# A change to a kernel

A Trainium2 kernel in Tile for eight cores. Each change is traced through the code before it is run; then its result is given, and at the end why.

## The inputs

From the reference program:

~~~python
kernel_name = 'mk_adj_preln_d2_adj_64_eb52b3'
_drawn_inputs = setup_float32
def setup_float32(seed: int = 0):
    np.random.seed(seed)
    _w = jnp.asarray
    def _rec_inputs():
        import jax
        import jax.numpy as jnp
        _gk = jax.random.key(0)
        x = -0.006082 + 1.001 * jax.random.normal(jax.random.fold_in(_gk, 1), (128, 128, 64), jnp.float32)
        _a = jax.random.bernoulli(jax.random.fold_in(_gk, 2), 0.0625, (128, 128, 128))
        _a = jnp.logical_or(_a, jnp.swapaxes(_a, -1, -2))
        _a = jnp.logical_or(_a, jnp.eye(128, dtype=bool))
        _af = _a.astype(jnp.float32)
        _af = _af * jax.random.uniform(jax.random.fold_in(_gk, 3), (128, 128, 128), jnp.float32, 0.05, 4.42607)
        adj = _af
        return x, adj
    x, adj = _rec_inputs()
    def _L0_gnn_setup():
        import jax, jax.numpy as jnp
        import numpy as np
        key = jax.random.key(0)
        ks = jax.random.split(key, 6)
        B, N, F, H, O = (2, 512, 64, 192, 64)
        x = jax.random.normal(ks[0], (B, N, F), dtype=jnp.float32)
        adj = jax.random.normal(ks[1], (B, N, N), dtype=jnp.float32)
        W1 = jax.random.normal(ks[2], (2 * F, H), dtype=jnp.float32) * (1.0 / np.sqrt(2 * F))
        b1 = jax.random.normal(ks[3], (H,), dtype=jnp.float32) * 0.02
        W2 = jax.random.normal(ks[4], (H, O), dtype=jnp.float32) * (1.0 / np.sqrt(H))
        b2 = jax.random.normal(ks[5], (O,), dtype=jnp.float32) * 0.02
        return {'x': x, 'adj': adj, 'W1': W1, 'b1': b1, 'W2': W2, 'b2': b2}
    _L0_gnn_all = _L0_gnn_setup()
    _L0_gnn_in = {k: v for k, v in _L0_gnn_all.items() if k in ('W1', 'b1', 'W2', 'b2', )}
    del _L0_gnn_all
    def _L1_gnn_setup():
        import jax, jax.numpy as jnp
        import numpy as np
        B, N, F_IN, F_OUT = (32, 2048, 64, 64)
        key = jax.random.key(0)
        k1, k2, k3 = jax.random.split(key, 3)
        vertices = jax.random.normal(k1, (B, N, F_IN), dtype=jnp.float32)
        g_mat = jax.random.uniform(k2, (B, N, N), dtype=jnp.float32)
        W = jax.random.normal(k3, (F_OUT, F_IN), dtype=jnp.float32) * (1.0 / np.sqrt(F_IN))
        return {'vertices': vertices, 'g_mat': g_mat, 'W': W}
    _L1_gnn_all = _L1_gnn_setup()
    _L1_gnn_in = {k: v for k, v in _L1_gnn_all.items() if k in ('W', )}
    del _L1_gnn_all
    return {
        "x": x,
        "adj": adj,
        "L0_gnn_W1": _L0_gnn_in["W1"],
        "L0_gnn_b1": _L0_gnn_in["b1"],
        "L0_gnn_W2": _L0_gnn_in["W2"],
        "L0_gnn_b2": _L0_gnn_in["b2"],
        "L1_gnn_W": _L1_gnn_in["W"],
    }
def setup_float32(seed=0):
    import zlib
    import numpy as np
    out = dict(_drawn_inputs(seed))
    spreads = {}
    factors = {}
    for name, (base, spread) in spreads.items():
        noise = np.random.default_rng([zlib.crc32(name.encode()), seed]).standard_normal(out[name].shape)
        drawn = base * np.exp(spread * noise) if base else spread * noise
        out[name] = jnp.asarray(drawn.astype(out[name].dtype))
    for name, factor in factors.items():
        out[name] = (out[name] * factor).astype(out[name].dtype)
    return out
def setup_inputs():
    return {k: jnp.asarray(v).astype(jnp.bfloat16) for k, v in setup_float32(0).items()}
~~~

## The kernel

This version passes the check below. Lines that stand in the diff are not repeated here, as marked.

~~~python
from contextlib import ExitStack
import concourse.bass as bass
from concourse import mybir
from concourse.masks import make_identity, make_upper_triangular
BF = mybir.dt.bfloat16
# ... lines 6 to 16 stand in the diff
def kernel(tc, ins, outs):
# ... lines 18 to 221 stand in the diff
~~~

## The check

Each version is built for the chip and then run in the instruction-level simulator with its race detector on. The run must end, and the outputs must be finite and agree with the reference within bounds. A version can fail by a data race, a semaphore race, a deadlock, NaN or inf, wrong values, a read of memory that it has not written, or a refusal by the build. The simulator fills memory that was never written with NaN and refuses most reads of bytes that still belong to an earlier tile. Tile gives a tile its slot at its first write; tiles of one tag take their slots in the order in which the code first writes them, while other ready work may be reordered; a deadlock over slots is found when the kernel is built. The race detector takes semaphore waits and drains, with what follows from them, as order. Queue order serves between TensorE's matmuls and transposes, except in the row-tile case below; on another engine it does not order a compute instruction's write after an earlier compute instruction's read, whatever the distance. It also counts as data races, when nothing orders them, two engines on one PSUM bank and 32-partition quadrant, reads included; two matmuls from different row tiles of one tiling mode into one bank and quadrant; and two Pool instructions in which different Q7 cores both read or both write the same 16 partitions, the cores being counted from each operand's start partition. A wait on an engine's compute instruction covers its earlier compute instructions. Most reads of SBUF or PSUM bytes last written under another tensor's name are refused, padding included.

## Change 1, to the kernel above

~~~diff
--- before.py
+++ after.py
@@ -6,11 +6,16 @@
 F32 = mybir.dt.float32
 ALU = mybir.AluOpType
 ACTF = mybir.ActivationFunctionType
+ENG = mybir.EngineType
 NG = 16
+NP = 8
 F = 64
 H = 192
-T0 = 34
-CHUNK = 8
+T0 = 19
+EB = 128
+NON = 512.0
+GROUPS = [[0], [1, 2], [3, 4], [5, 6], [7]]
+CHUNKS = [("A", 0, 8), ("B", 0, 8), ("X", 0, 8), ("A", 8, 8), ("B", 8, 8), ("X", 8, 8), ("L", 16, 3), ("X", 16, 3)]
 def input_shard_spec():
     s = ("core_a", "core_b", "hbm")
     return {"x": (s, None, None), "adj": (s, None, None)}
@@ -18,204 +23,509 @@
     nc = tc.nc
     x, adj, out = ins["x"], ins["adj"], outs[0]
     w1, b1, w2, b2, wl1 = (ins[k] for k in ("L0_gnn_W1", "L0_gnn_b1", "L0_gnn_W2", "L0_gnn_b2", "L1_gnn_W"))
+    mm = nc.tensor.matmul
+    kw = dict(skip_group_check=True)
+    act = nc.scalar.activation
+    dve, pool = nc.vector, nc.gpsimd
     with ExitStack() as es:
         cst = es.enter_context(tc.sbuf_pool(name="cst", bufs=1))
         wk = es.enter_context(tc.sbuf_pool(name="wk", bufs=2))
+        wk3 = es.enter_context(tc.sbuf_pool(name="wk3", bufs=3))
         ev = es.enter_context(tc.sbuf_pool(name="ev", bufs=3))
         pg = es.enter_context(tc.psum_pool(name="pg", bufs=2))
         pa = es.enter_context(tc.psum_pool(name="pa", bufs=2))
         pm = es.enter_context(tc.psum_pool(name="pm", bufs=2))
-        X = [cst.tile([128, 4, F], BF, name=f"X{q}") for q in range(4)]
-        A = [cst.tile([128, 4, 128], BF, name=f"A{q}") for q in range(4)]
-        for q in range(4):
-            (nc.scalar if q < 2 else nc.sync).dma_start(out=A[q][:], in_=adj[4 * q : 4 * q + 4].rearrange("g j k -> j g k"))
-            nc.sync.dma_start(out=X[q][:], in_=x[4 * q : 4 * q + 4].rearrange("g j f -> j g f"))
-        ident = cst.tile([128, 128], BF, name="ident")
-        make_identity(nc, ident[:])
-        tri = cst.tile([128, 128], BF, name="tri")
-        make_upper_triangular(nc, tri[:])
-        RC = cst.tile([128, 512], BF, name="RC")
-        nc.vector.memset(RC[:], 0.0)
-        W1a = cst.tile([128, H], BF, name="W1a")
-        W1b = cst.tile([128, H], BF, name="W1b")
+        A = cst.tile([128, NG, 128], BF, name="A")
+        X = cst.tile([128, NG, F], BF, name="X")
+        W1 = cst.tile([128, 2, H], BF, name="W1")
         W2t = cst.tile([128, F], BF, name="W2t")
-        W2s = cst.tile([64, F], BF, name="W2s")
         W2bd = cst.tile([128, 128], BF, name="W2bd")
         Wn = cst.tile([128, 128], BF, name="Wn")
         b2r = cst.tile([128, 2, F], BF, name="b2r")
         b1c = cst.tile([128, 2], BF, name="b1c")
-        nc.vector.memset(W2bd[:], 0.0)
-        nc.vector.memset(Wn[:], 0.0)
-        for p in (0, 64):
-            nc.gpsimd.dma_start(out=W1a[p : p + 64, :], in_=w1[0:64, :])
-            nc.gpsimd.dma_start(out=W1b[p : p + 64, :], in_=w1[64:128, :])
-            nc.gpsimd.dma_start(out=RC[p : p + 64, 3 * p : 3 * p + H], in_=w1[64:128, :])
-            nc.gpsimd.dma_start(out=W2bd[p : p + 64, p : p + 64], in_=w2[128:192, :])
-            nc.gpsimd.dma_start(out=Wn[p : p + 64, p : p + 64], in_=wl1[:, :])
-            nc.gpsimd.dma_start(out=b1c[p : p + 64, 1:2], in_=b1[128:192].unsqueeze(1))
-            nc.gpsimd.dma_start(out=b2r[:, p // 64, :], in_=b2[:].unsqueeze(0).broadcast_to([128, F]))
-        nc.gpsimd.dma_start(out=W2t[:], in_=w2[0:128, :])
-        nc.gpsimd.dma_start(out=W2s[:], in_=w2[128:192, :])
-        nc.gpsimd.dma_start(out=b1c[:, 0:1], in_=b1[0:128].unsqueeze(1))
+        RC = cst.tile([128, 384], BF, name="RC")
+        RA = cst.tile([128, 384], BF, name="RA")
+        VC = cst.tile([128, 128], BF, name="VC")
+        ident = cst.tile([128, 128], BF, name="ident")
+        tri = cst.tile([128, 128], BF, name="tri")
+        stri = cst.tile([128, 128], BF, name="stri")
+        trb = cst.tile([128, 128], BF, name="trb")
+        iot = cst.tile([128, EB], F32, name="iot")
+        iob = cst.tile([128, EB], F32, name="iob")
         b1f = cst.tile([128, 2], F32, name="b1f")
-        nc.vector.tensor_copy(b1f[:], b1c[:])
         epsc = cst.tile([128, 1], F32, name="epsc")
-        nc.vector.memset(epsc[:], 1e-5)
+        c512 = cst.tile([128, 1], F32, name="c512")
         o128 = cst.tile([128, 128], BF, name="o128")
-        nc.vector.memset(o128[:], 1.0 / 128.0)
         one = cst.tile([128, 1], BF, name="one")
-        nc.vector.memset(one[:], 1.0)
-        LA = cst.tile([128, 384], BF, name="LA")
-        nc.vector.memset(LA[:], 0.0)
-        for p in (0, 64):
-            nc.vector.tensor_tensor(LA[p : p + 64, 2 * p : 2 * p + 128], W1a[p : p + 64, 0:128], W1b[p : p + 64, 0:128], op=ALU.add)
-            nc.vector.tensor_tensor(LA[p : p + 64, 256 + p : 320 + p], W1a[p : p + 64, 128:192], W1b[p : p + 64, 128:192], op=ALU.add)
-        pw = pm.tile([128, 256], BF, name="pw", tag="mp")
-        nc.tensor.transpose(pw[:, 0:128], W1b[:, 0:128], ident[:])
-        nc.tensor.transpose(pw[0:64, 128:256], W1b[:, 128:192], ident[:])
+        S1 = cst.tile([128, H], BF, name="S1")
         W1bT = cst.tile([128, 256], BF, name="W1bT")
-        nc.vector.tensor_copy(W1bT[:, 0:128], pw[:, 0:128])
-        nc.vector.tensor_copy(W1bT[0:64, 128:256], pw[0:64, 128:256])
-        pv = pm.tile([128, F], F32, name="pv", tag="mp")
-        nc.tensor.matmul(pv[:], lhsT=W1bT[:, 0:128], rhs=W2t[:], start=True, stop=False)
-        nc.tensor.matmul(pv[:], lhsT=W1bT[0:64, 128:256], rhs=W2s[:], start=False, stop=True)
-        for p in (0, 64):
-            nc.vector.tensor_scalar(RC[p : p + 64, 384 + p : 448 + p], pv[p : p + 64, :], -1.0, None, op0=ALU.mult)
-        pwt = pm.tile([128, 128], BF, name="pwt", tag="mp")
-        nc.tensor.transpose(pwt[:], Wn[:], ident[:])
         WTbd = cst.tile([128, 128], BF, name="WTbd")
-        nc.vector.tensor_copy(WTbd[:], pwt[:])
-        adjT = [cst.tile([128, 512], BF, name=f"adjT{q}") for q in range(4)]
-        mkT = [cst.tile([128, 512], BF, name=f"mkT{q}") for q in range(4)]
-        rk = [cst.tile([128, 512], BF, name=f"rk{q}") for q in range(4)]
-        ne = [cst.tile([128, 4], F32, name=f"ne{q}") for q in range(4)]
-        hn = [cst.tile([128, 4, F], BF, name=f"hn{q}") for q in range(4)]
-        G = {}
+        XR = cst.tile([128, NG, F], F32, name="XR")
+        adjT = cst.tile([128, NG * 128], BF, name="adjT")
+        RK = cst.tile([128, NG * 128], BF, name="RK")
+        mks = cst.tile([128, NG * 128], BF, name="mks")
+        ne = cst.tile([128, NG], F32, name="ne")
+        offs = cst.tile([128, 2, NG], F32, name="offs")
+        E8 = [cst.tile([128, 8, 2, F], BF, name=f"E8_{p}") for p in range(NP)]
+        def adj_load(eng, a, b):
+            eng.dma_start(out=A[:, a:b, :], in_=adj[a:b].rearrange("g j k -> j g k"))
+        def x_load(eng, a, b):
+            eng.dma_start(out=X[:, a:b, :], in_=x[a:b].rearrange("g j f -> j g f"))
+        def gcols(g, n=1):
+            return slice(g * 128, (g + n) * 128)
         def layernorm_stats(xin, n, tag):
             st = wk.tile([128, n, 6], F32, name=f"st{tag}")
             mv = wk.tile([128, n, 2], F32, name=f"mv{tag}")
             for g in range(n):
-                nc.vector.bn_stats(out=st[:, g, :], in_=xin[:, g, :])
-                nc.vector.bn_aggr(out=mv[:, g, :], in_=st[:, g, :])
-            sd = wk.tile([128, n], F32, name=f"sd{tag}")
-            nc.scalar.activation(sd[:], mv[:, :, 1], ACTF.Sqrt, bias=epsc[:])
+                dve.bn_stats(out=st[:, g, :], in_=xin[:, g, :])
+                dve.bn_aggr(out=mv[:, g, :], in_=st[:, g, :])
             rs = wk.tile([128, n], F32, name=f"rs{tag}")
-            nc.vector.reciprocal(rs[:], sd[:])
+            act(rs[:], mv[:, :, 1], ACTF.Sqrt, bias=epsc[:])
+            dve.reciprocal(rs[:], rs[:])
             return mv, rs
-        def quad_prep(q):
-            pt = pm.tile([128, 512], BF, name="pt", tag="mp")
-            for g in range(4):
-                nc.tensor.transpose(pt[:, g * 128 : (g + 1) * 128], A[q][:, g, :], ident[:])
-            nc.scalar.activation(adjT[q][:], pt[:], ACTF.Copy)
-            nc.vector.tensor_scalar(mkT[q][:], adjT[q][:], 0.0, None, op0=ALU.is_gt)
-            pr = pm.tile([128, 512], F32, name="pr", tag="mp")
-            nc.tensor.matmul(pr[:], lhsT=tri[:], rhs=mkT[q][:], start=True, stop=True)
-            nc.vector.tensor_tensor(rk[q][:], pr[:], mkT[q][:], op=ALU.mult)
-            pd = pm.tile([128, 4], F32, name="pd", tag="mp")
-            for g in range(4):
-                nc.tensor.matmul(pd[:, g : g + 1], lhsT=mkT[q][:, g * 128 : (g + 1) * 128], rhs=one[:], start=(g == 0), stop=True, skip_group_check=True)
-            nc.vector.tensor_scalar(ne[q][:], pd[:], float(T0), float(-T0), op0=ALU.min, op1=ALU.add)
-            mv, rs = layernorm_stats(X[q], 4, "a")
-            xm = wk.tile([128, 4, F], F32, name="xm")
-            nc.gpsimd.tensor_tensor(xm[:], X[q][:], mv[:, :, 0:1].broadcast_to([128, 4, F]), op=ALU.subtract)
-            nc.gpsimd.tensor_tensor(hn[q][:], xm[:], rs[:].unsqueeze(2).broadcast_to([128, 4, F]), op=ALU.mult)
-        def quad_slots(q):
-            G[q] = wk.tile([128, T0, 512], BF, name="G")
-            for t in range(T0):
-                nc.vector.tensor_scalar(G[q][:, t, :], rk[q][:], float(t + 1), None, op0=ALU.is_equal)
-        def pair_prep(p):
-            q, o = p // 2, (p % 2) * 2
+        def ranks(grp):
+            g0, n = 2 * grp[0], 2 * len(grp)
+            c = gcols(g0, n)
+            yield "P"
+            pt = pm.tile([128, n * 128], BF, name="pt", tag="mp")
+            for g in range(n):
+                nc.tensor.transpose(pt[:, gcols(g)], A[:, g0 + g, :], ident[:])
+            yield "E"
+            act(adjT[:, c], pt[:], ACTF.Copy)
+            mk = wk.tile([128, n * 128], BF, name="mk")
+            dve.tensor_scalar(mk[:], adjT[:, c], 0.0, None, op0=ALU.is_gt)
+            yield "P"
+            pr = pm.tile([128, n * 128], F32, name="pr", tag="mp")
+            mm(pr[:], lhsT=trb[:], rhs=mk[:], start=True, stop=True)
+            yield "E"
+            act(RK[:, c], pr[:], ACTF.Identity, bias=c512[:])
+            dve.tensor_scalar(mks[:, c], RK[:, c], float(T0), None, op0=ALU.is_lt)
+            yield "P"
+            pd = pm.tile([128, 4 * n], F32, name="pd", tag="mp")
+            for g in range(n):
+                mm(pd[:, g : g + 1], lhsT=mk[:, gcols(g)], rhs=one[:], start=(g == 0), stop=True, **kw)
+            yield "E"
+            dve.tensor_scalar(ne[:, g0 : g0 + n], pd[:, 0:n], float(T0), float(-T0), op0=ALU.min, op1=ALU.add)
+            ov = wk.tile([128, n], BF, name="ov")
+            dve.tensor_scalar(ov[:], pd[:, 0:n], float(-T0), 0.0, op0=ALU.add, op1=ALU.max)
+            yield "P"
+            mm(pd[:, 2 * n : 3 * n], lhsT=stri[:], rhs=ov[:], start=False, stop=True, **kw)
+            mm(pd[:, 3 * n : 4 * n], lhsT=tri[:], rhs=ov[:], start=False, stop=True, **kw)
+            yield "E"
+            act(offs[:, :, g0 : g0 + n], pd[:, 2 * n : 4 * n].rearrange("p (a n) -> p a n", a=2), ACTF.Copy)
+        def overflow_edges(grp, lohi, res, pfx=""):
+            g0, n = 2 * grp[0], 2 * len(grp)
+            pl = cst if pfx else wk
+            yield "P"
+            pk = pm.tile([128, n * 128], BF, name="pk", tag="mp")
+            for g in range(n):
+                nc.tensor.transpose(pk[:, gcols(g)], RK[:, gcols(g0 + g)], ident[:])
+            yield "E"
+            rko = pl.tile([128, n, 128], BF, name=pfx + "rko")
+            jl = pl.tile([128, n, EB], BF, name=pfx + "jl")
+            J = pl.tile([128, n, EB], BF, name=pfx + "J")
+            for g in range(n):
+                lo, hi = lohi[:, 0, g0 + g : g0 + g + 1], lohi[:, 1, g0 + g : g0 + g + 1]
+                act(rko[:, g, :], pk[:, gcols(g)], ACTF.Identity, bias=lo)
+                pool.tensor_scalar(jl[:, g, :], iot[:], lo, None, op0=ALU.is_ge)
+                pool.tensor_scalar(J[:, g, :], iot[:], hi, None, op0=ALU.is_ge)
+            pool.tensor_tensor(J[:], J[:], jl[:], op=ALU.subtract)
+            yield "E"
+            yield "E"
+            yield "P"
+            pj = pm.tile([128, n * 128], BF, name="pj", tag="mp")
+            for g in range(n):
+                nc.tensor.transpose(pj[:, gcols(g)], J[:, g, :], ident[:])
+            yield "E"
+            JT = pl.tile([128, n, 128], BF, name=pfx + "JT")
+            act(JT[:].rearrange("p g j -> p (g j)"), pj[:], ACTF.Copy, scale=-1.0)
+            yield "P"
+            pq = pm.tile([128, n, EB], F32, name="pq", tag="mp")
+            for g in range(n):
+                mm(pq[:, g, :], lhsT=rko[:, g, :], rhs=J[:, g, :], start=True, stop=True, **kw)
+            yield "E"
+            K = pl.tile([128, n, EB], BF, name=pfx + "K")
+            dve.tensor_tensor(K[:], pq[:], iob[:].unsqueeze(1).broadcast_to([128, n, EB]), op=ALU.is_equal)
+            for i, p in enumerate(grp):
+                res[p] = (J, JT, K, 2 * i)
+        def nodes(p, res, pfx=""):
+            pl = cst if pfx else wk
+            yield "E"
+            xin = X[:, 2 * p : 2 * p + 2, :]
+            mv, rs = layernorm_stats(xin, 2, pfx + "a")
+            hn = wk.tile([128, 2, F], BF, name=pfx + "hn")
+            for g in range(2):
+                dve.tensor_scalar(hn[:, g, :], xin[:, g, :], mv[:, g, 0:1], rs[:, g : g + 1], op0=ALU.subtract, op1=ALU.mult)
+            if not pfx:
+                pool.tensor_copy(XR[:, 2 * p : 2 * p + 2, :], xin)
+            yield "P"
             ph = pm.tile([128, 128], BF, name="ph", tag="mp")
-            nc.tensor.transpose(ph[:], hn[q][:, o : o + 2, :].rearrange("p g f -> p (g f)"), ident[:])
-            hT = wk.tile([128, 128], BF, name="hT")
-            nc.vector.tensor_scalar(hT[:], ph[:], 0.0, None, op0=ALU.max)
-            pc = pm.tile([128, 512], F32, name="pc", tag="mp")
-            nc.tensor.matmul(pc[:], lhsT=hT[:], rhs=RC[:], start=True, stop=False, skip_group_check=True)
-            nc.tensor.matmul(pc[:, 384:512], lhsT=o128[:], rhs=b2r[:].rearrange("p a f -> p (a f)"), start=False, stop=True, skip_group_check=True)
-            C = wk.tile([128, 512], BF, name="C")
-            nc.scalar.activation(C[:], pc[:], ACTF.Copy)
+            nc.tensor.transpose(ph[:], hn[:].rearrange("p g f -> p (g f)"), ident[:])
+            yield "E"
+            hT = pl.tile([128, 128], BF, name=pfx + "hT")
+            dve.tensor_scalar(hT[:], ph[:], 0.0, None, op0=ALU.max)
+            yield "P"
+            pc = pm.tile([128, 384], F32, name="pc", tag="mp")
+            mm(pc[:], lhsT=hT[:], rhs=RC[:], start=True, stop=True)
+            yield "E"
+            C = pl.tile([128, 384], BF, name=pfx + "C")
+            act(C[:], pc[:], ACTF.Copy)
+            d = res.setdefault(p, {})
+            d["C"] = C
+            yield "P"
             pat = pm.tile([128, 384], F32, name="pat", tag="mp")
-            for i in range(3):
-                nc.tensor.matmul(pat[:, i * 128 : (i + 1) * 128], lhsT=LA[:, i * 128 : (i + 1) * 128], rhs=hT[:], start=True, stop=True, skip_group_check=True)
-            aT = wk.tile([128, 384], BF, name="aT")
-            nc.scalar.activation(aT[:, 0:256], pat[:, 0:256], ACTF.Identity, bias=b1f[:, 0:1])
-            nc.scalar.activation(aT[:, 256:384], pat[:, 256:384], ACTF.Identity, bias=b1f[:, 1:2])
-            ra = wk.tile([128, 384], BF, name="ra")
-            nc.vector.tensor_scalar(ra[:], aT[:], 0.0, None, op0=ALU.max)
-            return C, aT, ra
-        def pair_main(p, C, aT, ra):
-            q, o = p // 2, (p % 2) * 2
-            acc = pa.tile([128, 512], F32, name="acc")
-            mm = nc.tensor.matmul
-            kw = dict(skip_group_check=True)
-            for g in range(2):
-                mm(acc[:, g * F : (g + 1) * F], lhsT=mkT[q][:, (o + g) * 128 : (o + g + 1) * 128], rhs=C[:, 384 + g * F : 448 + g * F], start=(g == 0), stop=False, **kw)
-            mm(acc[:, 128:192], lhsT=ra[:, 0:128], rhs=W2t[:], start=False, stop=False, **kw)
-            mm(acc[:, 192:256], lhsT=ra[:, 128:256], rhs=W2t[:], start=False, stop=False, **kw)
-            mm(acc[:, 128:256], lhsT=ra[:, 256:384], rhs=W2bd[:], start=False, stop=True, **kw)
-            for t0 in range(0, T0, CHUNK):
-                n = min(CHUNK, T0 - t0)
-                for kind in range(3):
-                    gp = pg.tile([128, CHUNK, 128], F32, name="gp")
-                    for u in range(0, n, 4):
-                        m = min(4, n - u)
-                        def gsl(g):
-                            return G[q][:, t0 + u : t0 + u + m, (o + g) * 128 : (o + g + 1) * 128]
-                        if kind < 2:
-                            mm(gp[:, u : u + m, :], lhsT=C[:, kind * H : kind * H + 128], rhs=gsl(kind), start=True, stop=True, **kw)
+            mm(pat[:, 0:128], lhsT=RA[:, 0:128], rhs=hT[:], start=True, stop=True, **kw)
+            mm(pat[:, 128:256], lhsT=RA[:, H : H + 128], rhs=hT[:], start=True, stop=True, **kw)
+            for g in range(2):
+                mm(pat[64 * g : 64 * g + 64, 256:384], lhsT=RA[:, H * g + 128 : H * g + H], rhs=hT[:], start=True, stop=True, **kw)
+            yield "E"
+            aT = pl.tile([128, 384], BF, name=pfx + "aT")
+            act(aT[:, 0:256], pat[:, 0:256], ACTF.Identity, bias=b1f[:, 0:1])
+            act(aT[:, 256:384], pat[:, 256:384], ACTF.Identity, bias=b1f[:, 1:2])
+            ra = pl.tile([128, 384], BF, name=pfx + "ra")
+            pool.tensor_scalar(ra[:], aT[:], 0.0, None, op0=ALU.max)
+            d["aT"], d["ra"] = aT, ra
+            yield "P"
+            pan = pm.tile([128, 512], F32, name="pan", tag="mp")
+            mm(pan[:, 0:384], lhsT=hT[:], rhs=RA[:], start=True, stop=False, **kw)
+            mm(pan[:, 384:512], lhsT=hT[:], rhs=VC[:], start=False, stop=False, **kw)
+            mm(pan[:, 384:512], lhsT=o128[:], rhs=b2r[:].rearrange("p a f -> p (a f)"), start=False, stop=True, **kw)
+            yield "E"
+            AD = pl.tile([128, 512], BF, name=pfx + "AD")
+            act(AD[:], pan[:], ACTF.Copy)
+            d["AD"] = AD
+        def overflow_add(p, ovf, nd, acc, pfx=""):
+            J, JT, K, o = ovf[p]
+            C, aT, ra, AD = (nd[p][k] for k in ("C", "aT", "ra", "AD"))
+            pl = cst if pfx else wk
+            yield "P"
+            pe = pm.tile([128, 384], F32, name="pe", tag="mp")
+            for g in range(2):
+                c0 = g * H
+                mm(pe[:, g * 128 : (g + 1) * 128], lhsT=C[:, c0 : c0 + 128], rhs=K[:, o + g, :], start=(g == 0), stop=False, **kw)
+                mm(pe[:, g * 128 : (g + 1) * 128], lhsT=AD[:, c0 : c0 + 128], rhs=J[:, o + g, :], start=False, stop=True, **kw)
+            for M, oh in ((C, K), (AD, J)):
+                for g in range(2):
+                    c0 = g * H + 128
+                    mm(pe[g * 64 : g * 64 + 64, 256:384], lhsT=M[:, c0 : c0 + 64], rhs=oh[:, o + g, :], start=False, stop=(M is AD), **kw)
+            yield "E"
+            RO = pl.tile([128, 384], BF, name=pfx + "RO")
+            act(RO[:, 0:256], pe[:, 0:256], ACTF.Relu, bias=b1f[:, 0:1], scale=-1.0)
+            act(RO[:, 256:384], pe[:, 256:384], ACTF.Relu, bias=b1f[:, 1:2], scale=-1.0)
+            yield "P"
+            py = pm.tile([128, 128], F32, name="py", tag="mp")
+            mm(py[:, 0:64], lhsT=RO[:, 0:128], rhs=W2t[:], start=True, stop=False, **kw)
+            mm(py[:, 64:128], lhsT=RO[:, 128:256], rhs=W2t[:], start=False, stop=False, **kw)
+            mm(py[:, 0:128], lhsT=RO[:, 256:384], rhs=W2bd[:], start=False, stop=True, **kw)
+            yield "E"
+            Y = pl.tile([128, 128], BF, name=pfx + "Y")
+            dve.tensor_tensor(Y[:], py[:], b2r[:].rearrange("p a f -> p (a f)"), op=ALU.add)
+            yield "P"
+            if pfx:
+                fa = pm.tile([128, 128], F32, name="fa", tag="mp")
+                for g in range(2):
+                    mm(fa[:, g * F : (g + 1) * F], lhsT=JT[:, o + g, :], rhs=Y[:, g * F : (g + 1) * F], start=(g == 0), stop=True, **kw)
+                yield "E"
+                xr = XR[:, 2 * p : 2 * p + 2, :]
+                dve.tensor_tensor(xr, fa[:].rearrange("p (g f) -> p g f", g=2), xr, op=ALU.add)
+                return
+            a = acc[p]
+            for g in range(2):
+                mm(a[:, g * F : (g + 1) * F], lhsT=JT[:, o + g, :], rhs=Y[:, g * F : (g + 1) * F], start=False, stop=False, **kw)
+                mm(a[:, g * F : (g + 1) * F], lhsT=mks[:, gcols(2 * p + g)], rhs=AD[:, 384 + g * F : 448 + g * F], start=False, stop=False, **kw)
+            mm(a[:, 128:192], lhsT=ra[:, 0:128], rhs=W2t[:], start=False, stop=False, **kw)
+            mm(a[:, 192:256], lhsT=ra[:, 128:256], rhs=W2t[:], start=False, stop=False, **kw)
+            mm(a[:, 128:256], lhsT=ra[:, 256:384], rhs=W2bd[:], start=False, stop=True, **kw)
+        def run(gen):
+            for _ in gen:
+                pass
+        mx = []
+        def fallback_count():
+            allo = cst.tile([128, 1], F32, name="allo")
+            dve.tensor_reduce(allo[:], offs[:, 1, :], axis=mybir.AxisListType.X, op=ALU.max)
+            mxi = cst.tile([128, 1], mybir.dt.int32, name="mxi")
+            dve.tensor_copy(mxi[:], allo[:])
+            mx.append(mxi)
+        def fallback():
+            m = nc.values_load(mx[0][127:128, 0:1], min_val=0, max_val=128 * 128)
+            with tc.If(m > EB):
+                lohi = cst.tile([128, 2, NG], F32, name="lohi")
+                dve.tensor_copy(lohi[:], offs[:])
+                with tc.For_i(EB, m, EB):
+                    dve.tensor_scalar(lohi[:], lohi[:], float(-EB), None, op0=ALU.add)
+                    for p in range(NP):
+                        fo, fn = {}, {}
+                        run(overflow_edges([p], lohi, fo, "f"))
+                        run(nodes(p, fn, "f"))
+                        run(overflow_add(p, fo, fn, None, "f"))
+        def base(p, acc):
+            a = acc[p]
+            for g in range(2):
+                xr = XR[:, 2 * p + g, :]
+                dve.scalar_tensor_tensor(xr, a[:, 128 + g * F : 192 + g * F], ne[:, 2 * p + g : 2 * p + g + 1], xr, op0=ALU.mult, op1=ALU.add)
+            xr = XR[:, 2 * p : 2 * p + 2, :]
+            dve.tensor_tensor(xr, a[:, 0:128].rearrange("p (g f) -> p g f", g=2), xr, op=ALU.add)
+        def tail(p, cc):
+            xr = XR[:, 2 * p : 2 * p + 2, :]
+            yield "E"
+            mv, rs = layernorm_stats(xr, 2, "b")
+            nmr = wk.tile([128, 2], F32, name="nmr")
+            dve.scalar_tensor_tensor(nmr[:], mv[:, :, 0], -1.0, rs[:], op0=ALU.mult, op1=ALU.mult)
+            h2 = wk.tile([128, 2, F], BF, name="h2")
+            for g in range(2):
+                act(h2[:, g, :], xr[:, g, :], ACTF.Relu, bias=nmr[:, g : g + 1], scale=rs[:, g : g + 1])
+            yield "P"
+            pg2 = pm.tile([128, 256], F32, name="pg2", tag="mp")
+            for g in range(2):
+                mm(pg2[g * 64 : g * 64 + 64, 0:128], lhsT=h2[:, g, :], rhs=adjT[:, gcols(2 * p + g)], start=True, stop=True, **kw)
+            yield "E"
+            agT = wk.tile([128, 128], BF, name="agT")
+            act(agT[:], pg2[:, 0:128], ACTF.Copy)
+            yield "P"
+            mm(pg2[:, 128:256], lhsT=agT[:], rhs=WTbd[:], start=True, stop=True, **kw)
+            yield "E"
+            y = wk.tile([128, 2, F], BF, name="y")
+            dve.tensor_tensor(y[:], pg2[:, 128:256].rearrange("p (g f) -> p g f", g=2), xr, op=ALU.add)
+            cc.remote_dma_broadcast_einops(E8[p][:], y[:], remote_sem=cc.sems[p], repeat="R p g f -> S p R g f")
+        G = {}
+        gdone = {}
+        of_pair = {p: gi for gi, grp in enumerate(GROUPS) for p in grp}
+        def slot(gi, t):
+            grp = GROUPS[gi]
+            n = 256 * len(grp)
+            if gi not in G:
+                G[gi] = wk.tile([128, T0, n], BF, name="G")
+            c = 256 * grp[0]
+            dve.tensor_scalar(G[gi][:, t, :], RK[:, c : c + n], float(t), None, op0=ALU.is_equal)
+            gdone[gi] = t + 1
+        def slots_upto(gi, t):
+            for u in range(gdone.get(gi, 0), t):
+                slot(gi, u)
+        acc, nd, ovf = {}, {}, {}
+        def gather(p, ch):
+            kind, t0, n = ch
+            gi = of_pair[p]
+            slots_upto(gi, t0 + n)
+            j0 = 256 * GROUPS[gi].index(p)
+            C = nd[p]["C"]
+            gp = pg.tile([128, 8, 128], F32, name="gp")
+            def gsl(g, u, m):
+                return G[gi][:, t0 + u : t0 + u + m, j0 + g * 128 : j0 + (g + 1) * 128]
+            if kind == "L":
+                for g in range(2):
+                    mm(gp[:, 4 * g : 4 * g + n, :], lhsT=C[:, g * H : g * H + 128], rhs=gsl(g, 0, n), start=True, stop=True, **kw)
+                return gp
+            for u in range(0, n, 4):
+                m = min(4, n - u)
+                if kind == "X":
+                    for g in range(2):
+                        mm(gp[g * 64 : g * 64 + 64, u : u + m, :], lhsT=C[:, g * H + 128 : g * H + H], rhs=gsl(g, u, m), start=True, stop=True, **kw)
+                else:
+                    g = "AB".index(kind)
+                    mm(gp[:, u : u + m, :], lhsT=C[:, g * H : g * H + 128], rhs=gsl(g, u, m), start=True, stop=True, **kw)
+            return gp
+        def v4(t, n):
+            return t[:].rearrange("p (a u) j -> p a u j", a=2)[:, :, 0:n, :]
+        def evac(p, ch, gp):
+            kind, t0, n = ch
+            Et = ev.tile([128, 8, 128], BF, name="E")
+            if kind == "L":
+                act(v4(Et, n), v4(gp, n), ACTF.Copy)
+            else:
+                act(Et[:, 0:n, :], gp[:, 0:n, :], ACTF.Copy)
+            return Et
+        def slotmax(p, ch, Et):
+            kind, t0, n = ch
+            aT = nd[p]["aT"]
+            R = ev.tile([128, 8, 128], BF, name="R")
+            if kind == "L":
+                a = aT[:, 0:256].rearrange("p (a j) -> p a j", a=2)
+                for g in range(2):
+                    dve.tensor_tensor(R[:, 4 * g : 4 * g + n, :], Et[:, 4 * g : 4 * g + n, :], a[:, g, :].unsqueeze(1).broadcast_to([128, n, 128]), op=ALU.max)
+            else:
+                i = "ABX".index(kind)
+                dve.tensor_tensor(R[:, 0:n, :], Et[:, 0:n, :], aT[:, gcols(i)].unsqueeze(1).broadcast_to([128, n, 128]), op=ALU.max)
+            return R
+        def slotsum(p, ch, R):
+            kind, t0, n = ch
+            first = p not in acc
+            if first:
+                acc[p] = pa.tile([128, 512], F32, name="acc")
+            a = acc[p]
+            if kind == "X":
+                for u in range(n):
+                    mm(a[:, 0:128], lhsT=R[:, u, :], rhs=W2bd[:], start=False, stop=False, **kw)
+                return
+            for g in range(2):
+                if kind == "L" or kind == "AB"[g]:
+                    for u in range(n):
+                        mm(a[:, g * F : (g + 1) * F], lhsT=R[:, u + (4 * g if kind == "L" else 0), :], rhs=W2t[:], start=first and u == 0, stop=False, **kw)
+        order = {ENG.PE, ENG.Activation, ENG.DVE}
+        with tc.collective(replica_groups=[list(range(8))], shared_outs=[e[:] for e in E8], sems=8) as cc, tc.manual_schedule(engines=order):
+            adj_load(nc.sync, 0, 2)
+            x_load(nc.sync, 0, 2)
+            for d in range(2):
+                nc.scalar.dma_start(out=W1[64 * d : 64 * d + 64, :, :], in_=w1[:, :].rearrange("(a f) h -> f a h", a=2))
+            make_identity(nc, ident[:])
+            make_upper_triangular(nc, tri[:])
+            pool.memset(RC[:], 0.0)
+            pool.memset(RA[:], 0.0)
+            nc.sync.dma_start(out=b1c[:, 0:1], in_=b1[0:128].unsqueeze(1))
+            for d in (0, 64):
+                nc.sync.dma_start(out=b1c[d : d + 64, 1:2], in_=b1[128:192].unsqueeze(1))
+            nc.scalar.dma_start(out=W2t[:], in_=w2[0:128, :])
+            adj_load(nc.sync, 2, 6)
+            x_load(nc.sync, 2, 16)
+            adj_load(nc.sync, 6, 10)
+            adj_load(nc.sync, 10, 16)
+            dve.memset(W2bd[:], 0.0)
+            dve.memset(Wn[:], 0.0)
+            dve.memset(epsc[:], 1e-5)
+            dve.memset(c512[:], NON)
+            dve.memset(o128[:], 1.0 / 128.0)
+            dve.memset(one[:], 1.0)
+            for d in (0, 64):
+                pool.dma_start(out=W2bd[d : d + 64, d : d + 64], in_=w2[128:192, :])
+            pool.dma_start(out=b2r[:], in_=b2[:].unsqueeze(0).unsqueeze(0).broadcast_to([128, 2, F]))
+            for d in (0, 64):
+                pool.dma_start(out=Wn[d : d + 64, d : d + 64], in_=wl1[:, :])
+            pool.iota(iot[:], pattern=[[1, EB]], base=0, channel_multiplier=0, allow_small_or_imprecise_dtypes=True)
+            pool.iota(iob[:], pattern=[[-1, EB]], base=-T0, channel_multiplier=0, allow_small_or_imprecise_dtypes=True)
+            dve.tensor_tensor(stri[:], tri[:], ident[:], op=ALU.subtract)
+            dve.scalar_tensor_tensor(trb[:], ident[:], -NON, stri[:], op0=ALU.mult, op1=ALU.add)
+            rg = ranks(GROUPS[0])
+            ng = nodes(0, nd)
+            def upto(gen, k):
+                for _ in range(k):
+                    next(gen, None)
+            upto(rg, 3)
+            dve.tensor_tensor(S1[:], W1[:, 0, :], W1[:, 1, :], op=ALU.add)
+            act(RC[0:64, 0:H], W1[0:64, 1, :], ACTF.Copy)
+            act(RC[64:128, H : 2 * H], W1[64:128, 1, :], ACTF.Copy)
+            upto(rg, 1)
+            upto(ng, 2)
+            upto(rg, 1)
+            for d in range(2):
+                dve.tensor_scalar(RA[64 * d : 64 * d + 64, H * d : H * d + H], S1[64 * d : 64 * d + 64, :], 1.0, None, op0=ALU.mult)
+            dve.tensor_copy(b1f[:], b1c[:])
+            upto(ng, 3)
+            slots_upto(0, 4)
+            upto(ng, 2)
+            upto(ng, 1)
+            slots_upto(0, 8)
+            def weights():
+                yield "P"
+                pw = pm.tile([128, 384], BF, name="pw", tag="mp")
+                nc.tensor.transpose(pw[:, 0:128], W1[:, 1, 0:128], ident[:])
+                nc.tensor.transpose(pw[0:64, 128:256], W1[:, 1, 128:H], ident[:])
+                nc.tensor.transpose(pw[:, 256:384], Wn[:], ident[:])
+                yield "E"
+                act(W1bT[:, 0:128], pw[:, 0:128], ACTF.Copy)
+                act(W1bT[0:64, 128:256], pw[0:64, 128:256], ACTF.Copy)
+                act(WTbd[:], pw[:, 256:384], ACTF.Copy)
+                dve.memset(VC[:], 0.0)
+                yield "P"
+                pv = pm.tile([128, F], F32, name="pv", tag="mp")
+                mm(pv[:], lhsT=W1bT[:, 0:128], rhs=W2t[:], start=True, stop=False)
+                mm(pv[:], lhsT=W1bT[0:64, 128:256], rhs=W2bd[0:64, 0:64], start=False, stop=True)
+                yield "E"
+                for d in (0, 64):
+                    act(VC[d : d + 64, d : d + 64], pv[d : d + 64, :], ACTF.Copy, scale=-1.0)
+            side = []
+            done = set()
+            def add(key, gen):
+                st = [key, gen, next(gen, None)]
+                side.append(st)
+            def advance(st):
+                st[2] = next(st[1], None)
+                if st[2] is None:
+                    side.remove(st)
+                    done.add(st[0])
+            def force(*keys):
+                for st in list(side):
+                    if st[0] in keys:
+                        while st[2] is not None:
+                            advance(st)
+            def phase(ph, limit):
+                k = 0
+                for st in list(side):
+                    if k == limit:
+                        break
+                    if st[2] == ph:
+                        advance(st)
+                        k += 1
+            add("w", weights())
+            side.append(["r0", rg, "P"])
+            add("e0", overflow_edges(GROUPS[0], offs, ovf))
+            flow = [(p, ch) for p in range(NP) for ch in CHUNKS]
+            N = len(flow)
+            nchk = len(CHUNKS)
+            gp, Et, R = {}, {}, {}
+            FBP = 2
+            for i in range(N + 2):
+                p, c = divmod(i, nchk)
+                if i < N:
+                    if c == 0:
+                        if p:
+                            force(f"n{p}", f"r{of_pair[p]}")
+                        if p == FBP:
+                            force(*[f"r{k}" for k in range(len(GROUPS))])
+                            fallback()
+                            for q in range(p - 1):
+                                add(f"t{q}", tail(q, cc))
+                        if p == 0:
+                            add("r1", ranks(GROUPS[1]))
+                            add("n1", nodes(1, nd))
+                            add("r2", ranks(GROUPS[2]))
+                            add("r3", ranks(GROUPS[3]))
+                            add("r4", ranks(GROUPS[4]))
                         else:
-                            mm(gp[0:64, u : u + m, :], lhsT=C[:, 128:192], rhs=gsl(0), start=True, stop=True, **kw)
-                            mm(gp[64:128, u : u + m, :], lhsT=C[:, 320:384], rhs=gsl(1), start=True, stop=True, **kw)
-                    ab = aT[:, kind * 128 : (kind + 1) * 128].unsqueeze(1).broadcast_to([128, n, 128])
-                    R = ev.tile([128, CHUNK, 128], BF, name="R")
-                    E = ev.tile([128, CHUNK, 128], BF, name="E")
-                    nc.scalar.activation(E[:, 0:n, :], gp[:, 0:n, :], ACTF.Copy)
-                    nc.vector.tensor_tensor(R[:, 0:n, :], E[:, 0:n, :], ab, op=ALU.max)
-                    last = t0 + n >= T0
-                    for u in range(n):
-                        if kind < 2:
-                            mm(acc[:, kind * F : (kind + 1) * F], lhsT=R[:, u, :], rhs=W2t[:], start=False, stop=False, **kw)
+                            if p + 1 < NP:
+                                add(f"n{p + 1}", nodes(p + 1, nd))
+                            gi = of_pair[p]
+                            if gi + 1 < len(GROUPS) and GROUPS[gi][-1] == p:
+                                add(f"e{gi + 1}", overflow_edges(GROUPS[gi + 1], offs, ovf))
+                    if i == 2:
+                        force("w")
+                        side.insert(0, ["n0", ng, "P"])
+                    if c == 3:
+                        if p == 0:
+                            force("w", "n0", "r0", "e0")
                         else:
-                            mm(acc[:, 0:128], lhsT=R[:, u, :], rhs=W2bd[:], start=False, stop=(last and u == n - 1), **kw)
-            return acc
-        def pair_tail(p, acc, E8, cc):
-            q, o = p // 2, (p % 2) * 2
-            t1 = wk.tile([128, 2, F], F32, name="t1")
-            for g in range(2):
-                nc.vector.scalar_tensor_tensor(t1[:, g, :], acc[:, 128 + g * F : 192 + g * F], ne[q][:, o + g : o + g + 1], X[q][:, o + g, :], op0=ALU.mult, op1=ALU.add)
-            x2 = wk.tile([128, 2, F], F32, name="x2")
-            nc.vector.tensor_tensor(x2[:], acc[:, 0:128].rearrange("p (g f) -> p g f", g=2), t1[:], op=ALU.add)
-            mv, rs = layernorm_stats(x2, 2, "b")
-            xm2 = wk.tile([128, 2, F], F32, name="xm2")
-            nc.vector.tensor_tensor(xm2[:], x2[:], mv[:, :, 0:1].broadcast_to([128, 2, F]), op=ALU.subtract)
-            h2 = wk.tile([128, 2, F], BF, name="h2")
-            nc.vector.scalar_tensor_tensor(h2[:], xm2[:], 0.0, rs[:].unsqueeze(2).broadcast_to([128, 2, F]), op0=ALU.max, op1=ALU.mult)
-            pg2 = pm.tile([128, 128], F32, name="pg2", tag="mp")
-            for g in range(2):
-                nc.tensor.matmul(pg2[g * 64 : g * 64 + 64, :], lhsT=h2[:, g, :], rhs=adjT[q][:, (o + g) * 128 : (o + g + 1) * 128], start=True, stop=True, skip_group_check=True)
-            agT = wk.tile([128, 128], BF, name="agT")
-            nc.scalar.activation(agT[:], pg2[:], ACTF.Copy)
-            po = pm.tile([128, 128], F32, name="po", tag="mp")
-            nc.tensor.matmul(po[:], lhsT=agT[:], rhs=WTbd[:], start=True, stop=True)
-            y = wk.tile([128, 2, F], BF, name="y")
-            nc.vector.tensor_tensor(y[:], po[:].rearrange("p (g f) -> p g f", g=2), x2[:], op=ALU.add)
-            cc.remote_dma_broadcast_einops(E8[:], y[:], remote_sem=cc.sems[p], repeat="R p g f -> S p R g f")
-        E8 = [cst.tile([128, 8, 2, F], BF, name=f"E8_{p}") for p in range(8)]
-        ov = out.rearrange("(r g) j f -> j r g f", r=8)
-        with tc.collective(replica_groups=[list(range(8))], shared_outs=[e[:] for e in E8], sems=8) as cc:
-            quad_prep(0)
-            quad_slots(0)
-            pp = pair_prep(0)
-            for p in range(8):
-                if p % 2 == 0 and p < 6:
-                    quad_prep(p // 2 + 1)
-                nxt = pair_prep(p + 1) if p < 7 else None
-                if p % 2 == 0 and p < 6:
-                    quad_slots(p // 2 + 1)
-                acc = pair_main(p, *pp)
-                pair_tail(p, acc, E8[p], cc)
-                pp = nxt
-            for p in range(8):
+                            force(f"e{of_pair[p]}")
+                        add(f"o{p}", overflow_add(p, ovf, nd, acc))
+                    if p == 0 and c == 6:
+                        add("e1", overflow_edges(GROUPS[1], offs, ovf))
+                    if p == FBP - 1 and c == nchk - 2:
+                        force(*[f"r{k}" for k in range(len(GROUPS))])
+                        fallback_count()
+                    gp[i] = gather(*flow[i])
+                phase("P", 2)
+                if i >= 2:
+                    slotsum(*flow[i - 2], R.pop(i - 2))
+                if i < N:
+                    Et[i] = evac(*flow[i], gp.pop(i))
+                if 1 <= i <= N:
+                    R[i - 1] = slotmax(*flow[i - 1], Et.pop(i - 1))
+                phase("E", 3)
+                if i >= 2 and (i - 2) % nchk == nchk - 1:
+                    q = (i - 2) // nchk
+                    force(f"o{q}")
+                    base(q, acc)
+                    if q >= FBP - 1:
+                        add(f"t{q}", tail(q, cc))
+                if i < N:
+                    gi = of_pair[p]
+                    grp = GROUPS[gi]
+                    if gdone[gi] < T0:
+                        slots_upto(gi, min(T0, gdone[gi] + 2))
+                    elif gi + 1 < len(GROUPS) and f"r{gi + 1}" in done and p == grp[-1]:
+                        slots_upto(gi + 1, min(T0, gdone.get(gi + 1, 0) + 2))
+            while side:
+                phase("P", 2)
+                phase("E", 3)
+            ov = out.rearrange("(r g) j f -> j r g f", r=8)
+            for p in range(NP):
                 cc.wait_inc(cc.sems[p], 16, acquire=[E8[p][:]])
                 for g in range(2):
                     nc.sync.dma_start(out=ov[:, :, 2 * p + g, :], in_=E8[p][:, :, g, :])
~~~

### Trace

1. The hunks in order.
 - Constants: `T0` 34 to 19; `EB = 128`; pairs regrouped by `GROUPS`; slot work cut by `CHUNKS`, 8 per pair.
 - Tiles: per-quad tiles merge into `A`, `X`, `adjT`, `RK`, `mks`, `ne`; `offs` and `XR` are new. Pools `pg`, `pa` and `pm` stay at `bufs=2`; a new `wk3` is added.
 - `ranks`, `overflow_edges`, `nodes`, `overflow_add` and `tail` become generators yielding "P" or "E". Their PSUM tiles all use tag `mp` of `pm`.
 - A runtime fallback (`tc.If`, `tc.For_i`) handles more than `EB` overflow edges.
 - The driver is a 66-trip software pipeline under `tc.manual_schedule(engines=order)`, with PE, Activation and DVE in `order`. The remote broadcasts and `wait_inc` stay.

2. PSUM space. `gp` is [128, 8, 128] F32, 4 KiB or 2 banks, times 2 makes 4. `acc` takes 2 and `mp` takes 2, so the total is 8. The Trainium skill's PSUM page gives 8 banks of 2 KiB, so it fits exactly, and at most two `mp` tiles can be alive.

3. Rank arithmetic. `trb = stri - 512*I`; after the `c512` bias, `RK` is the zero-based rank on an edge and at least 512 elsewhere. bf16 rounding above 512 cannot bring a value below 19, so `mks` and `is_equal t` are right.

4. Sign of the overflow path. `J = (iot>=hi) - (iot>=lo)` is -1 inside an edge range, so `pq = -(rank+lo)` matches `iob = -e-19`. `pe` is c - a, and `Relu` with `scale=-1.0` and bias b1 gives relu(a + b1 - c). `JT` is negated back by `scale=-1.0`. Unused edge columns meet zero rows of `JT`. This is consistent.

5. Accumulation bits. The first A chunk writes `acc` with `start=first and u == 0`, which clears the bank for all four quadrants. Columns 64:256 then meet clear bits and overwrite on first use. `pe`, `py` and `pan` follow the same pattern, with a first matmul of 128 output partitions. By the skill's PSUM page this is sound.

6. Fallback. `fallback()` is emitted at pair 2, while `XR` of pairs 3 to 7 is written only by the later `nodes`. If the branch ran, it would add to unwritten `XR`. With edge probability about 0.121, mean overflow is near 70 per graph with a spread near 17, so crossing 128 is unlikely but not excluded. This remains a possible fault only.

7. Lifetime of `mp` tiles. Most are written at one "P" and read at the next "E". Two kinds last longer: `pg2` in `tail`, and `pd` in `ranks`. `pd` is written by `mm(pd[:, g : g + 1], ...)`, read for `ne` and `ov`, then written again by `mm(pd[:, 2 * n : 3 * n], lhsT=stri[:], ...)`. Between those stages `pd` holds a slot while its generator stands at "P". Question: can both slots be held that way when another tile is first written?

8. Opening states. `rg` is advanced 3+1+1 = 5 times and stands before `pd`, matching `side.append(["r0", rg, "P"])`. `ng` is advanced 2+3+2+1 = 8 times and stands before `pan`, matching "P". At i=0 the list is w, r0, e0, r1, n1, r2, r3, r4.
 - i=0: P takes w (`pw`) and r0 (`pd`). E takes w, r0 and n1, and n1 moves to P.
 - i=1: P takes w (`pv`) and r0 (second `pd` write). E ends both.
 - i=2: n0 is inserted first. P takes n0 (`pan`) and e0 (`pk`). E ends n0; e0 reads `offs`, already written by r0.

9. Trips 3 to 6. At i=3, `force("w", "n0", "r0", "e0")` finishes e0, and `o0` is appended after r4: list r1, n1, r2, r3, r4, o0. `phase("P", 2)` scans from the front.
 - i=3: r1 `pt`, n1 `ph`; both E stages follow.
 - i=4: r1 `pr`, n1 `pc`.
 - i=5: r1 `pd`, n1 `pat`; r1 stands at P holding `pd`.
 - i=6: e1 is appended. r1 makes its second `pd` write, n1 writes `pan`; E ends both. Two tiles were alive, so this closes.

10. Trips 7 to 9. The list is r2, r3, r4, o0, e1. `o0` has never advanced, because two entries ahead of it were at P on every trip.
 - i=7: P takes r2 `pt` and r3 `pt`; E evacuates both.
 - i=8: n2 is appended. P takes r2 `pr` and r3 `pr`; E evacuates both and starts n2.
 - i=9: P takes r2 `pd` and r3 `pd`, filling both slots. E emits `ne` and `ov` for each, and both stand at "P" with their second `pd` writes still to come.

11. Still at i=9: `(i - 2) % nchk == nchk - 1` is 7 == 7, so q = 0 and `force(f"o{q}")` runs `o0` to its end. Its first stage is `pe = pm.tile([128, 384], F32, name="pe", tag="mp")` with its matmuls. That is a third live `mp` tile. Could a reader already emitted free a slot? The `ne` and `ov` reads do not end `pd`: the stri and tri matmuls and the copy into `offs` belong to the same tile and are emitted only at i=10 or later.

12. Could PE run those later matmuls first? `manual_schedule` names `ENG.PE` in its set. Its implementation is not printed, but the name and the deliberate interleaving indicate code order on PE. Then PE stands at the first `pe` matmul, waiting for a `pd` release; both releases need PE matmuls behind it. That is a cycle, and Tile finds slot cycles at build. r4 and e1 have not started, so no other tile could free a slot.

13. Recheck of the count. `phase` uses `list(side)` and breaks at k == limit, and r2 precedes r3, r4 and o0 from insertion at i=0. The yields of `ranks` are P, E, P, E, P, E, P, E, so three P advances at i=7, 8, 9 reach `pd` exactly. The count stands.

14. Remaining places. Later trips pair `pg2` with one other tile: at i=28, t2 makes its second `pg2` write beside n4 `pan`, two tiles. `acc` rotates safely: `base(p)` at i=8p+9 precedes the first write of pair p+2 at i=8p+18.

15. Weighing. The slot cycle at i=9 depends on no data and no timing, PE keeping code order is enough for it, and it is met at build. The fallback's unwritten `XR` depends on the data and would come later. Forecast: the build finds a deadlock, with two `pd` tiles holding both `mp` slots while `pe` of `overflow_add(0)` waits.

Verdict before the run: it deadlocks (chance of passing: 10 in 100).

### Result

The version deadlocked.

~~~text
concourse.bass_interp.DeadlockException: Deadlock detected!
Tile pe_569 (needed by I-570, InstMatmult from kernel.py::205) is waiting for a slot of tag 'mp' of pool 'pm' (bufs=2); all of that tag's slots are held by pd_546, pd_551.
If the tiles on a line above must be live at the same time, raise bufs= for their tag or give some of them another tag.
Core 0, ins I-571, InstMatmult from kernel.py::206 deadlocked waiting for instruction I-570, InstMatmult from kernel.py::205 to start in instruction I-571
Core 0, ins I-572, InstMatmult from kernel.py::205 deadlocked waiting for instruction I-571, InstMatmult from kernel.py::206 to start in instruction I-572
Core 0, ins I-573, InstMatmult from kernel.py::206 deadlocked waiting for instruction I-572, InstMatmult from kernel.py::205 to start in instruction I-573
Core 0, ins I-573, InstMatmult from kernel.py::206 deadlocked waiting for instruction I-571, InstMatmult from kernel.py::206 to start in instruction I-573
Core 0, ins I-574, InstMatmult from kernel.py::210 deadlocked waiting for instruction I-573, InstMatmult from kernel.py::206 to start in instruction I-574
Core 0, ins I-574, InstMatmult from kernel.py::210 deadlocked waiting for instruction I-571, InstMatmult from kernel.py::206 to start in instruction I-574
Core 0, ins I-575, InstMatmult from kernel.py::210 deadlocked waiting for instruction I-574, InstMatmult from kernel.py::210 to start in instruction I-575
Core 0, ins I-576, InstMatmult from kernel.py::210 deadlocked waiting for instruction I-573, InstMatmult from kernels/tile_own_c
~~~

## Trying a fix

Steps 10 and 11 found this: `pd_546` and `pd_551` are the `pd` tiles of r2 and r3, and `pe_569` is o0's `pe` at i=9. Offsets need their own `mp` tile, ending every hold across "P"; `pg2` in `tail` has the same slip.

~~~diff
--- before.py
+++ after.py
@@ -110,8 +110,9 @@
             dve.tensor_scalar(ov[:], pd[:, 0:n], float(-T0), 0.0, op0=ALU.add, op1=ALU.max)
             yield "P"
-            mm(pd[:, 2 * n : 3 * n], lhsT=stri[:], rhs=ov[:], start=False, stop=True, **kw)
-            mm(pd[:, 3 * n : 4 * n], lhsT=tri[:], rhs=ov[:], start=False, stop=True, **kw)
-            yield "E"
-            act(offs[:, :, g0 : g0 + n], pd[:, 2 * n : 4 * n].rearrange("p (a n) -> p a n", a=2), ACTF.Copy)
+            pf = pm.tile([128, 2 * n], F32, name="pf", tag="mp")
+            mm(pf[:, 0:n], lhsT=stri[:], rhs=ov[:], start=True, stop=True, **kw)
+            mm(pf[:, n : 2 * n], lhsT=tri[:], rhs=ov[:], start=False, stop=True, **kw)
+            yield "E"
+            act(offs[:, :, g0 : g0 + n], pf[:].rearrange("p (a n) -> p a n", a=2), ACTF.Copy)
         def overflow_edges(grp, lohi, res, pfx=""):
             g0, n = 2 * grp[0], 2 * len(grp)
@@ -283,8 +284,9 @@
             act(agT[:], pg2[:, 0:128], ACTF.Copy)
             yield "P"
-            mm(pg2[:, 128:256], lhsT=agT[:], rhs=WTbd[:], start=True, stop=True, **kw)
+            po = pm.tile([128, 128], F32, name="po", tag="mp")
+            mm(po[:], lhsT=agT[:], rhs=WTbd[:], start=True, stop=True, **kw)
             yield "E"
             y = wk.tile([128, 2, F], BF, name="y")
-            dve.tensor_tensor(y[:], pg2[:, 128:256].rearrange("p (g f) -> p g f", g=2), xr, op=ALU.add)
+            dve.tensor_tensor(y[:], po[:].rearrange("p (g f) -> p g f", g=2), xr, op=ALU.add)
             cc.remote_dma_broadcast_einops(E8[p][:], y[:], remote_sem=cc.sems[p], repeat="R p g f -> S p R g f")
         G = {}
~~~

Every `mp` tile now goes from one "P" to the next "E". Recounting all trips, at most two are at "E" together and `phase("E", 3)` reaches both, so each `force` starts with no unfinished tile. PSUM stays at 8 banks. Opening the fresh bank with `start=True` lets the second product overwrite. Left over are the fallback's unwritten `XR`, reached only above 128 overflow edges, and a race or slot fault that the build stop hid. Chance of passing: 77 in 100.

The patched version passed the check.

The run confirms that the slot cycle is gone and that no later fault appears in the check; the patched version was not run on a chip. The patch cures the fault and gives up no part of the change. The `po` hunk was not tested alone, so its need is unproven. Still to mend is `fallback()`, emitted at pair 2 before the `nodes` of pairs 3 to 7 write `XR`; no run is shown to have taken that branch.

## Why change 1 failed

The deciding rule is that a tile keeps its slot until its last access, so a pause between two accesses holds the slot even when nothing is in flight. The build's message names the two holders and the tile that waits. The code shows the rest: each `pd` had been read for `ne` and `ov`, but its second matmuls and the copy into `offs` were still to come. Those matmuls stand behind the waiting `pe` matmul in TensorE's order, so neither slot could be released.

Before the change, `quad_prep` wrote `pd` and read it once, with no yield between, and `pair_tail` already gave its second product a tile of its own, `po`.

On a chip. The build stops while the instructions are being ordered, so no program exists and nothing reaches a chip.

The trace in hindsight. The forecast was right. Steps 10 and 11 decided it, and the passing run of the patched version bears out their count.

Step 12 rested on the unprinted behaviour of `manual_schedule`; the message's chain of matmuls waiting for their predecessor to start agrees with code order on TensorE.

Step 6's doubt stays open. The patched version leaves `fallback()` where it was, and its pass does not show the branch sound, since nothing printed shows that the branch was taken.

To carry over. When generators that share the slots of one tag are interleaved in a fixed engine order, list at every yield which tiles still await a later access. Check each new tile against the slots left, whether its generator is forced or advanced in turn: if none is left, some holder's last access must not stand behind the new tile's first write.
